# Two attention stages, each followed by a routed mixture of experts

A Trainium2 kernel in raw Bass, and a series of changes to it. Each change is traced through the code, then its result is given.

The kernel normalises 32 token tiles of 128 rows, runs two attention stages, and routes tokens through two banks of eight experts. The five queues are filled at build time by `Lane` objects, whose marks are counts on one semaphore per engine and whose waits name marks that are already queued. `Ring` hands out buffer slots and PSUM banks, asserts that a slot is free when taken, and makes the taker wait for the last readers' marks. The second attention is scheduled by a table: `at` enters each call under a step and a rank, and `run` emits the calls by step and then by rank. There, `c_qkv` and `c_low` fill `q_rows` and `k_rows`, `u_cols` transposes them, and `u_scores`, `u_exp`, `u_values` and `u_out` handle four heads at a time.

## The inputs

The reference program's inputs, by name, type and shape:

~~~text
L0_attn_x: float32 [8, 512, 256]
L0_attn_wq: float32 [64, 256]
L0_attn_wk: float32 [64, 256]
L0_attn_wv: float32 [64, 256]
L0_attn_wo: float32 [256, 64]
L0_ffn_gate_w: float32 [8, 256]
L0_ffn_wg: float32 [8, 256, 352]
L0_ffn_wu: float32 [8, 256, 352]
L0_ffn_wd: float32 [8, 352, 256]
L0_ffn_swg: float32 [256, 704]
L0_ffn_swu: float32 [256, 704]
L0_ffn_swd: float32 [704, 256]
L1_attn_Wq: float32 [256, 256]
L1_attn_bq: float32 [256]
L1_attn_Wk: float32 [256, 256]
L1_attn_bk: float32 [256]
L1_attn_Wv: float32 [256, 256]
L1_attn_bv: float32 [256]
L1_attn_Wp: float32 [256, 256]
L1_attn_bp: float32 [256]
L1_ffn_W1: float32 [8, 256, 1024]
L1_ffn_W2: float32 [8, 1024, 256]
L1_ffn_Wg: float32 [256, 8]
L1_ffn_bg: float32 [8]
~~~

## The kernel

This version passes the check below. Parts that the changes do not touch are left out, as marked.

~~~python
from contextlib import ExitStack
import concourse.bass as bass
from concourse import mybir
F32 = mybir.dt.float32
F32R = mybir.dt.float32r
BF16 = mybir.dt.bfloat16
I32 = mybir.dt.int32
ALU = mybir.AluOpType
ACT = mybir.ActivationFunctionType
AX = mybir.AxisListType
P = 128
B, N, E = 8, 512, 256
TPB = N // P
NT = B * TPB
EC = E // P
D0 = 64
NX = 8
TOP0, TOP1 = 2, 1
INTER = 352
SI = 704
HID = 1024
NBLK0 = NT * TOP0 + NX - 1
NBLK1 = NT * TOP1 + NX - 1
H, DH = 16, 16
G = 4
SLOT = 64
EPS = 1e-5
MASKED = -3.0e38
class Lane:
    def __init__(self, sem):
        self.sem, self.count, self.todo, self.seen = sem, 0, [], {}
    def wait(self, *marks):
        for sem, value in marks:
            if self.seen.get(sem.name, 0) < value:
                self.seen[sem.name] = value
                self.todo.append(lambda e, sem=sem, value=value: e.wait_ge(sem, value))
    def do(self, emit):
        self.todo.append(emit)
    def mark(self, emit):
        self.count += 1
        self.todo.append(lambda e: emit(e).then_inc(self.sem, 1))
        return (self.sem, self.count)
    def dma(self, channel, emit):
        channel[1] += 16
        self.todo.append(lambda e: emit(e).then_inc(channel[0], 16))
        return (channel[0], channel[1])
class Ring:
    def __init__(self, slots, readers=None):
        self.slots, self.readers, self.at = slots, {} if readers is None else readers, 0
        self.taken = set()
    def take(self, lane):
        slot = self.slots[self.at % len(self.slots)]
        self.at += 1
        assert slot not in self.taken, slot
        self.taken.add(slot)
        for part in slot if isinstance(slot, tuple) else (slot,):
            lane.wait(*self.readers.get(part, ()))
        return slot
    def give(self, slot, *marks):
        self.taken.remove(slot)
        for part in slot if isinstance(slot, tuple) else (slot,):
            self.readers[part] = marks
def pipeline(n, steps):
    for t in range(n + len(steps) - 1):
        for k in reversed(range(len(steps))):
            if 0 <= t - k < n:
                steps[k](t - k)
def build(nc, a, out):
    ctx = ExitStack()
    with ctx:
        def sb(name, shape, dt=F32):
            return ctx.enter_context(nc.sbuf_tensor(name, shape, dt))
        def sem(name):
            return ctx.enter_context(nc.semaphore(name))
        def channel(name):
            return [sem(name), 0]
        X = sb("X", [P, NT, E])
        ARENA = 32768
        arena_at = nc.sbuf_base
        arena = sb("arena", [P, ARENA])
        def over(name, word, shape, dt):
            return nc.alloc_sbuf_tensor_at(name, shape, dt, offset=arena_at + 4 * word)
# ... lines 83 to 115 left out
        normed = [nc.dram_tensor(f"normed{l}", [NT * P, E], F32, kind="Internal").ap() for l in range(2)]
        resid = nc.dram_tensor("resid", [NT * P, E], F32, kind="Internal").ap()
        results = nc.dram_tensor("results", [NBLK0 * P, E], F32, kind="Internal").ap()
        psum = ctx.enter_context(nc.psum_tensor("psum", [P, 8, 512], F32))
        bank_readers = {}
        def banks(slots):
            return Ring(slots, bank_readers)
# ... lines 123 to 135 left out
        def carve(t, at, *shape):
            n = 1
            for s in shape:
                n *= s
            v = t[:, at:at + n]
            names = "abcd"[:len(shape)]
            if len(shape) > 1:
                v = v.rearrange(f"p ({' '.join(names)}) -> p {' '.join(names)}",
                                **{k: s for k, s in zip(names, shape)})
            return v
        wu0 = carve(arena, 0, NX, EC, 2 * INTER)
        DC = 3
        IC = [P, P, INTER - 2 * P]
        wd0 = carve(arena, 11264, NX, DC, E)
        sgu = carve(arena, 17408, EC, 2, SI)
        SC = [P] * 5 + [SI - 5 * P]
# ... lines 152 to 164 left out
        made = pool.mark(lambda e: e.memset(ident[:, :], 0.0))
        pool.wait(made)
        k_ident = pool.mark(lambda e: e.affine_select(
            out=ident[:, :], in_=ident[:, :], compare_op=ALU.not_equal, fill=1.0, base=0,
# ... lines 169 to 171 left out
        made = pool.mark(lambda e: e.memset(before[:, :], 1.0))
        pool.wait(made)
        pool.do(lambda e: e.affine_select(out=before[:, :], in_=before[:, :], compare_op=ALU.is_gt, fill=0.0,
                                          base=0, pattern=[[1, P]], channel_multiplier=-1))
# ... lines 176 to 182 left out
        made = pool.mark(lambda e: e.iota(token_of[:, 0, 0:1], [[1, 1]], base=0, channel_multiplier=1))
        dve.wait(made)
        dve.do(lambda e: e.tensor_copy(row_no[:, :], token_of[:, 0, 0:1]))
        made = dve.mark(lambda e: e.memset(restart[:, :, :], 1.0))
        dve.wait(made)
        dve.do(lambda e: e.memset(restart[:, :, 0:1], 0.0))
        dve.do(lambda e: e.tensor_scalar(blk_first[:, :], blk_no[:, 0:NT], float(P), None, ALU.mult))
# ... lines 190 to 217 left out
        def norm_stats(b):
            for t in range(b * TPB, (b + 1) * TPB):
                tile_stats(t)
            norm_scale(b)
        def tile_stats(t):
            dve.wait(k_resid[t])
            k_stats[t] = dve.mark(lambda e: e.bn_stats(stats[:, t % (2 * TPB), :], X[:, t, :]))
        def norm_scale(b):
            ts = range(b * TPB, (b + 1) * TPB)
            dve.wait(k_stats[ts[-1]])
            for t in ts:
                m = dve.mark(lambda e, t=t: e.bn_aggr(mv[:, t, :], stats[:, t % (2 * TPB), :]))
            dve.wait(m)
            s = slice(b * TPB, (b + 1) * TPB)
            m = dve.mark(lambda e: e.tensor_scalar(veps[:, s], mv[:, s, 1], EPS, None, ALU.add))
            pool.wait(m)
            k_rstd[b] = pool.mark(lambda e: e.tensor_tensor(rstd[:, s], veps[:, s], minus_half[:, s], ALU.pow))
        def norm_apply(t, dst):
            dve.wait(k_rstd[t // TPB])
            return dve.mark(lambda e: e.tensor_scalar(dst, X[:, t, :], mv[:, t, 0:1], rstd[:, t:t + 1],
                                                      ALU.subtract, ALU.mult))
# ... lines 239 to 241 left out
        def norm_batch(b, ring):
            s = ring.take(dve)
            for t in range(TPB):
                m = norm_apply(b * TPB + t, xn[:, s, t, :])
            return s, m
        def keep_normed(l, b, s, k):
            sp.wait(k)
            return sp.dma(c_norm_out[s], lambda e: e.dma_start(
                normed[l].rearrange("(b t p) c -> p b t c", p=P, t=TPB)[:, b, :, :], xn[:, s, :, :]))
# ... lines 251 to 277 left out
        def a_norm(b):
            st[b]["xn"] = norm_batch(b, xn_ring)
        def a_turn(b):
            s, k = st[b]["xn"]
            xs = xnT_ring.take(act)
            dve.wait(*xnT_ring.readers.get(xs, ()))
            st[b]["xnT"] = xs, transpose_batch(s, k, xnT[:, xs, :, :], tr_banks, xn_ring)
        def a_qkv(b):
# ... lines 286 to 300 left out
            for c in range(EC):
                emit = lambda e, c=c: e.matmul(psum[0:D0, bq, :], w_q[:, c, :], xnT[:, xs, c, :],
                                               start=(c == 0), stop=(c == EC - 1))
                m = pe.mark(emit) if c else pe.do(emit)
            xnT_ring.give(xs, m)
            qs = qT_readers.take(dve)
# ... lines 307 to 310 left out
        def a_energy(b):
# ... lines 312 to 314 left out
            for t in range(TPB):
                emit = lambda e, t=t: e.matmul(psum[0:D0, bk, 0:D0], kv_sb[:, s, t, D0:2 * D0], kv_sb[:, s, t, 0:D0],
                                               start=(t == 0), stop=(t == TPB - 1))
                m = pe.mark(emit) if t == TPB - 1 else pe.do(emit)
            kv_readers.give(s, m)
            q = en_readers.take(act)
# ... lines 321 to 335 left out
        def a_out(b):
# ... lines 337 to 339 left out
            for h in range(TPB // 2):
                bk = a_banks.take(pe)
                for u in range(2):
                    t = 2 * h + u
                    emit = lambda e, t=t, u=u, bk=bk: e.matmul(
                        psum[:, bk, u * E:(u + 1) * E], qT_sb[0:D0, qs, t * P:(t + 1) * P], ew_sb[0:D0, s, :],
                        start=True, stop=True)
                    m = pe.mark(emit) if u else pe.do(emit)
                t0 = b * TPB + 2 * h
                dve.wait(m)
# ... lines 350 to 356 left out
        def gate(l, b, src, ks, ring):
            pe.wait(k_wa, *ks)
            bk = ring.take(pe)
            for t in range(TPB):
                for c in range(EC):
                    emit = lambda e, t=t, c=c: e.matmul(
                        psum[:, bk, t * NX:(t + 1) * NX], src[:, c, t * P:(t + 1) * P], w_gate[:, l, c, :],
                        start=(c == 0), stop=(c == EC - 1))
                    m = pe.mark(emit) if (t, c) == (TPB - 1, EC - 1) else pe.do(emit)
            dve.wait(m)
            k = dve.mark(lambda e: e.tensor_copy(
# ... lines 368 to 370 left out
        def m_norm(b):
            s, k = norm_batch(b, xn_ring)
            st[b]["xn2"] = s, k, keep_normed(0, b, s, k)
        def m_turn(b):
            s, k, kept = st[b]["xn2"]
            st[b]["kept"] = kept
            st[b]["xnT_all"] = transpose_batch(s, k, xnT_all[:, b, :, :], tr_banks, xn_ring, kept)
        def m_gate(b):
            st[b]["gate"] = gate(0, b, xnT_all[:, b, :, :], st[b]["xnT_all"], a_banks)[1]
        found = {}
        def route(l, k_logits, ring, at):
            top, nblk = (TOP0, TOP1)[l], (NBLK0, NBLK1)[l]
            names = ["lg", "sc", "eq", "cand", "hot0", "hot1", "tot", "incl", "slot"]
            v = {n: carve(work, at + 256 * i, NT, NX) for i, n in enumerate(names[:8])}
# ... lines 385 to 387 left out
            def step(emit):
                m = dve.mark(emit)
                dve.wait(m)
                return m
            dve.wait(k_logits, k_const, k_bias)
            if l == 0:
# ... lines 394 to 405 left out
                yield
            else:
                step(lambda e: e.tensor_tensor(v["sc"], logits[:, :, :], each(b_gate[:, :]), ALU.add))
                yield
# ... lines 410 to 424 left out
            if top == 2:
# ... lines 426 to 437 left out
                chosen = v["eq"]
            else:
                chosen = v["hot0"]
            pe.wait(k)
# ... lines 442 to 469 left out
            yield
            first = small[:, 10, 0:NX]
            step(lambda e: e.tensor_tensor(first, upto, n_x, ALU.subtract))
            yield
            step(lambda e: e.tensor_scalar(first, first, float(P), None, ALU.mult))
            yield
            step(lambda e: e.tensor_tensor(tot, tot, first.rearrange("p (x o) -> p x o", o=1).broadcast_to([P, NX, NT]),
                                           ALU.add))
            yield
            slot = carve(work, at + 256 * 7, NT, NX)
            k = step(lambda e: e.tensor_tensor(slot, rank, tot.rearrange("p x t -> p t x"), ALU.add))
            yield
            ring.give(k_bank, k)
            for j in range(top):
                step(lambda e, j=j: e.tensor_tensor(v["cand"], slot, v[f"hot{j}"], ALU.mult))
                yield
                step(lambda e: e.tensor_reduce(sm(11), v["cand"], AX.X, ALU.add))
                yield
                k_slot = step(lambda e, j=j: e.tensor_copy(slot_of[:, (0, TOP0)[l] + j, :], sm(11)))
                yield
            ends = carve(work, at, nblk, NX)
            step(lambda e: e.tensor_tensor(
                ends, blk_no[:, 0:nblk].rearrange("p (b o) -> p b o", o=1).broadcast_to([P, nblk, NX]),
                upto.rearrange("p (o x) -> p o x", o=1).broadcast_to([P, nblk, NX]), ALU.is_ge))
            yield
            which = carve(work, at + 256 * 3, nblk)
            step(lambda e: e.tensor_reduce(which, ends, AX.X, ALU.add))
            yield
            k_expert = step(lambda e: e.tensor_scalar(blk_expert[:, l, 0:nblk], which, float(NX - 1), None, ALU.min))
            yield
            found["slot", l], found["expert", l] = k_slot, k_expert
        def invert(l, ring, at, kept):
            top, nblk = (TOP0, TOP1)[l], (NBLK0, NBLK1)[l]
            CH = 4
            hot_r = [carve(work, at + i * CH * P // 2, CH * P // 2).bitcast(BF16)
                     .rearrange("p (t r) -> p t r", t=CH) for i in range(2)]
            at_b = at + CH * P
            nb = CH * 3 * nblk // 2
            hot_b = [carve(work, at_b + i * nb, nb).bitcast(BF16)
                     .rearrange("p (t k b) -> p t k b", t=CH, k=3) for i in range(2)]
            part = small[:, 0:4, :]
            bk = ring.take(pe)
            piece = Ring([0, 1])
            k_slot = found["slot", l]
            dve.wait(*kept)
            last = (top - 1, NT // CH - 1)
            for j in range(top):
                col = (0, TOP0)[l] + j
                dve.wait(k_slot)
                ints = [part[:, i, :].bitcast(I32) for i in range(2)]
                dve.do(lambda e, col=col: e.tensor_scalar(ints[0], slot_of[:, col, :], P - 1, None, ALU.bitwise_and))
                k = dve.mark(lambda e, col=col: e.tensor_scalar(ints[1], slot_of[:, col, :], P.bit_length() - 1, None,
                                                                ALU.arith_shift_right))
                dve.wait(k)
                k = dve.mark(lambda e: e.tensor_copy(part[:, 2:4, :], part[:, 0:2, :].bitcast(I32)))
                dve.wait(k)
                for q in range(NT // CH):
                    s = piece.take(dve)
                    ts = slice(q * CH, (q + 1) * CH)
                    spread = lambda v, n: v.rearrange("p (t o) -> p t o", o=1).broadcast_to([P, CH, n])
                    repeat = lambda v: v.rearrange("p (o n) -> p o n", o=1).broadcast_to([P, CH, v.shape[1]])
                    dve.do(lambda e, s=s, ts=ts: e.tensor_tensor(
                        hot_r[s], repeat(count[:, :]), spread(part[:, 2, ts], P), ALU.is_equal))
                    k = dve.mark(lambda e, s=s, ts=ts: e.tensor_tensor(
                        hot_b[s][:, :, 2, :], repeat(blk_no[:, 0:nblk]), spread(part[:, 3, ts], nblk), ALU.is_equal))
                    dve.wait(k)
                    kb = dve.mark(lambda e, s=s, ts=ts: e.tensor_tensor(
                        hot_b[s][:, :, 0, :], hot_b[s][:, :, 2, :], spread(count[:, ts], nblk), ALU.mult))
                    kc = dve.mark(lambda e, s=s: e.tensor_scalar(
                        hot_b[s][:, :, 1, :], hot_b[s][:, :, 2, :], row_no[:, 0:1], None, ALU.mult))
                    pe.wait(kc)
                    for t in range(CH):
                        first, final = (j, q, t) == (0, 0, 0), (j, q, t) == (*last, CH - 1)
                        emit = lambda e, s=s, t=t, first=first, final=final: e.matmul(
                            psum[:, bk, 0:3 * nblk], hot_r[s][:, t, :], hot_b[s][:, t, :, :].rearrange("p k b -> p (k b)"),
                            start=first, stop=final)
                        m = pe.mark(emit) if t == CH - 1 else pe.do(emit)
                    piece.give(s, m)
                    yield
            tile_no, row, taken = (psum[:, bk, i * nblk:(i + 1) * nblk] for i in range(3))
            f = [carve(work, at + i * P, nblk) for i in range(3)]
            dve.wait(m)
            k = dve.mark(lambda e: e.tensor_copy(f[0], row))
            dve.wait(k)
            k = dve.mark(lambda e: e.scalar_tensor_tensor(f[1], tile_no, float(P), f[0], ALU.mult, ALU.add))
            dve.wait(k)
            k_token = dve.mark(lambda e: e.tensor_copy(token_of[:, l, 0:nblk], f[1]))
            if l == 1:
                k = dve.mark(lambda e: e.scalar_tensor_tensor(f[2], taken, -float(2 * NT * P), f[1], ALU.mult, ALU.add))
# ... lines 559 to 569 left out
        NC = len(SC)
        sh = {}
        def s_up(b, c):
# ... lines 573 to 575 left out
            for u in range(2):
                for k in range(EC):
                    emit = lambda e, u=u, k=k: e.matmul(
                        psum[0:w, pair[u], :], sgu[:, k, u, c * P:c * P + w], xnT_all[:, b, k, :],
                        start=(k == 0), stop=(k == EC - 1))
                    m = pe.mark(emit) if k else pe.do(emit)
                if u == 0:
                    mg = m
# ... lines 584 to 592 left out
        def s_down(b, c):
# ... lines 594 to 599 left out
            for t in range(TPB):
                emit = lambda e, t=t: e.matmul(
                    psum[:, ys[t // 2], (t % 2) * E:(t % 2 + 1) * E], aT_s[0:w, q, t * P:(t + 1) * P], sdn[0:w, c, :],
                    start=(c == 0 and t % 2 == 0), stop=(c == NC - 1 and t % 2 == 1), skip_group_check=True)
                m = pe.mark(emit) if t == TPB - 1 else pe.do(emit)
            aT_ring.give(q, m)
            if c == NC - 1:
# ... lines 607 to 614 left out
        def run(todo):
            for step in sorted(todo):
                for _, f, args in sorted(todo[step], key=lambda x: x[0]):
                    f(*args)
        def at(todo, step, rank, f, *args):
            todo.setdefault(step, []).append((rank, f, args))
        def load_attention_weights():
            sp.wait(*[m for marks in qT_readers.readers.values() for m in marks])
            sp.dma(c_wc, lambda e: e.dma_start(w_qkv, a["wqkvT"].rearrange("(c p) n -> p c n", p=P)))
            found["wc"] = sp.dma(c_wc, lambda e: e.dma_start(w_p, a["wpT"].rearrange("(c p) n -> p c n", p=P)))
        def find_rows(l, k_gate, ring, at_route, at_invert, kept):
            yield from route(l, k_gate, ring, at_route)
            yield from invert(l, ring, at_invert, kept)
        finder = []
        def find_some(n):
            if not finder:
                finder.append(find_rows(0, st[B - 1]["gate"], a_banks, 2048, 0, [st[b]["kept"] for b in (B - 2, B - 1)]))
            for _ in range(n):
                next(finder[0], None)
        ab = {}
        A_STEPS = [norm_stats, a_norm, a_turn, a_qkv, a_energy, a_fold, a_out, norm_stats, m_norm, m_turn, m_gate]
        PACE, LEAD = 3, 11
# ... lines 637 to 650 left out
        def load_rows(l, b, ring, xs, k_all):
            s = ring.take(pool)
            pool.wait(*k_all)
            return s, pool.dma(c_rows[s], lambda e: e.indirect_dma_start(
                out=xs[:, s, :], out_offset=None, in_=normed[l],
                in_offset=bass.IndirectOffsetOnAxis(ap=token_of[:, l, b:b + 1], axis=0)))
        def turn_rows(s, k, xs, xsT, bring, tring, ring):
            pe.wait(k)
            bk = bring.take(pe)
            for c in range(EC):
                emit = lambda e, c=c: e.transpose(psum[:, bk, c * P:(c + 1) * P], xs[:, s, c * P:(c + 1) * P], ident[:, :])
                m = pe.mark(emit) if c else pe.do(emit)
            ring.give(s, m)
            q = tring.take(act)
# ... lines 665 to 668 left out
        def keep_result(b, bk, m, y, y_ring, bring):
            s = y_ring.take(dve)
            dve.wait(m)
            k = dve.mark(lambda e: e.tensor_copy(y[:, s, :], psum[:, bk, 0:E]))
            bring.give(bk, k)
            sp.wait(k)
            k = sp.dma(c_res[s], lambda e: e.dma_start(results[b * P:(b + 1) * P, :], y[:, s, :]))
            y_ring.give(s, k)
            return k
        def experts0():
# ... lines 679 to 688 left out
            def load(b):
                if b < 3:
                    pool.wait(k_resid[NT - 1])
                it[b]["xs"] = load_rows(0, b, rx, xs, all_normed)
            def turn(b):
                if b == 0:
                    act.wait(k_resid[NT - 1])
                it[b]["xsT"] = turn_rows(*it[b]["xs"], xs, xsT, t_banks, rt, rx)
# ... lines 697 to 700 left out
                def emit_up(e):
                    x = e.value_load(blk_expert[0:1, 0, b:b + 1], min_val=0, max_val=NX - 1)
                    for u in range(2):
                        for c in range(EC):
                            m = e.matmul(psum[:, pair[u], 0:INTER], xsT[:, q, c * P:(c + 1) * P],
                                         wu0[:, bass.ds(x, 1), c, u * INTER:(u + 1) * INTER],
                                         start=(c == 0), stop=(c == EC - 1))
                    return m
# ... lines 709 to 717 left out
            def turn_h(b):
# ... lines 719 to 721 left out
                for c in range(DC):
                    emit = lambda e, c=c: e.transpose(psum[0:IC[c], bk, c * P:(c + 1) * P],
                                                      hsil[:, s, c * P:c * P + IC[c]], ident[:, :])
                    m = pe.mark(emit) if c == DC - 1 else pe.do(emit)
                rh.give(s, m)
                q = ra.take(dve)
# ... lines 728 to 736 left out
                def emit_down(e):
                    x = e.value_load(blk_expert[0:1, 0, b:b + 1], min_val=0, max_val=NX - 1)
                    for c in range(DC):
                        m = e.matmul(psum[:, bk, 0:E], aT[0:IC[c], q, c * P:(c + 1) * P],
                                     wd0[0:IC[c], bass.ds(x, 1), c, :], start=(c == 0), stop=(c == DC - 1))
                    return m
# ... lines 743 to 745 left out
                k_done[b % 3] = keep_result(b, bk, m, y, ry, o_banks)
            pipeline(NBLK0, [load, lambda b: None, turn, up, turn_h, down])
            return list(k_done.values()), it[NBLK0 - 1]["done"]
        k_res0, k_experts0 = experts0()
        def fetch(t, j):
            s = got_ring.take(pool)
            pool.wait(*k_res0)
            k = pool.dma(c_gath[s], lambda e: e.indirect_dma_start(
                out=c_got[:, s, :], out_offset=None, in_=results,
                in_offset=bass.IndirectOffsetOnAxis(ap=slot_of[:, j, t:t + 1], axis=0)))
            got[t, j] = s, k
        def add_fetched(t, j):
            s, k = got[t, j]
            dve.wait(k, k_resid[t])
            k = dve.mark(lambda e: e.scalar_tensor_tensor(
                X[:, t, :], c_got[:, s, :], top_w[:, j, t:t + 1], X[:, t, :], ALU.mult, ALU.add))
            got_ring.give(s, k)
            k_resid[t] = k
        got, got_ring = {}, Ring([0, 1])
        ROWS_S, ROWS_T = 3 * DH, 3 * DH + 2
        NG = H // G
        q_rowsv = q_rows[:, :, :, :].rearrange("p s t (h f) -> p s t h f", f=SLOT)
        k_rowsv = k_rows[:, :, :].rearrange("p t (h f) -> p t h f", f=SLOT)
        v32 = carve(arena, 20480, 2, TPB, H, 2 * DH)
        pT = carve(arena, 24576, 4, G, 3 * P)
        qk = carve(work, 4096, 2, 2 * E)
        masked = carve(work, 5120, 2 * 3 * P // 2).bitcast(BF16).rearrange("p (s n) -> p s n", s=2)
        masked_ring = Ring([0, 1])
        oT = carve(work, 5632, N)
        o = carve(work, 6144, TPB, E)
        oT2 = carve(work, 7168, EC, N)
        mx = small[:, 0:4, :].rearrange("p a b -> p (a b)").rearrange("p (s t h) -> p s t h", s=2, t=TPB)
        rec = small[:, 4, 0:TPB * G].rearrange("p (t g) -> p t g", t=TPB)
        s_banks = banks([0, 1, 2, 3, 4, 5, 6])
        O_BANK = banks([7])
        qkv_ring, pT_ring = Ring([0, 1]), Ring([0, 1, 2, 3])
        q_ring, k_ring, v_ring = Ring([0, 1]), Ring([0]), Ring([0, 1])
        o_ring, oT_ring, oT2_ring, rec_ring = (Ring([0]) for _ in range(4))
        ct = [dict() for _ in range(B)]
        un = [dict() for _ in range(B * NG)]
        def window(i):
            return max(i - 1, 0) * P, min(i + 2, TPB) * P
        pool.wait(k_experts0)
        act.wait(k_experts0)
        dve.wait(k_experts0)
        pool.do(lambda e: e.memset(v32, 0.0))
        pool.do(lambda e: e.memset(q_rows[:, :, :, :].bitcast(F32), 0.0))
        k_pads = pool.mark(lambda e: e.memset(k_rows[:, :, :].bitcast(F32), 0.0))
        pool.wait(k_pads)
        pool.do(lambda e: e.memset(v32[:, :, :, :, DH:DH + 1], 1.0))
        k_pads = pool.mark(lambda e: e.memset(k_rowsv[:, :, :, ROWS_S:ROWS_T].bitcast(F32), 1.0))
        act.wait(k_pads)
        dve.wait(k_pads)
        def c_norm(b, *tiles):
            if tiles[0] == 0:
                ct[b]["xn_slot"] = xn_ring.take(dve)
            s = ct[b]["xn_slot"]
            for t in tiles:
                k = norm_apply(b * TPB + t, xn[:, s, t, :])
            ct[b]["xn"] = s, k
        def c_turn(b):
            s, k = ct[b]["xn"]
            pool.wait(k, k_bias)
            t0 = b * TPB
            kb = pool.mark(lambda e: e.tensor_tensor(
                X[:, t0:t0 + TPB, :], X[:, t0:t0 + TPB, :],
                b_p[:, :].rearrange("p (o c) -> p o c", o=1).broadcast_to([P, TPB, E]), ALU.add))
            for t in range(TPB):
                k_resid[t0 + t] = kb
            xs = xnT_ring.take(act)
            dve.wait(*xnT_ring.readers.get(xs, ()))
            ct[b]["xnT"] = xs, transpose_batch(s, k, xnT[:, xs, :, :], s_banks, xn_ring)
        def c_qkv(b, t):
            xs, ks = ct[b]["xnT"]
            pe.wait(k_wc, *ks)
            if t == 0:
                ct[b]["q"], ct[b]["k"], ct[b]["v"] = q_ring.take(act), k_ring.take(act), v_ring.take(dve)
                dve.wait(*q_ring.readers.get(ct[b]["q"], ()), *k_ring.readers.get(0, ()))
            qs, vs = ct[b]["q"], ct[b]["v"]
            bqk, bv = s_banks.take(pe), s_banks.take(pe)
            for bk, n0, n1 in ((bqk, 0, 2 * E), (bv, 2 * E, 3 * E)):
                for c in range(EC):
                    emit = lambda e, bk=bk, n0=n0, n1=n1, c=c: e.matmul(
                        psum[:, bk, 0:n1 - n0], xnT[:, xs, c, t * P:(t + 1) * P], w_qkv[:, c, n0:n1],
                        start=(c == 0), stop=(c == EC - 1))
                    m = pe.mark(emit) if c else pe.do(emit)
                if bk == bqk:
                    mqk = m
            if t == TPB - 1:
                xnT_ring.give(xs, m)
            s = qkv_ring.take(dve)
            dve.wait(mqk, k_bias)
            k = dve.mark(lambda e: e.tensor_tensor(qk[:, s, :], psum[:, bqk, :], b_qkv[:, 0:2 * E], ALU.add))
            s_banks.give(bqk, k)
            dve.wait(m)
            heads = lambda v: v.rearrange("p (h d) -> p h d", d=DH)
            kv_done = dve.mark(lambda e: e.tensor_tensor(
                v32[:, vs, t, :, 0:DH], heads(psum[:, bv, 0:E]), heads(b_qkv[:, 2 * E:3 * E]), ALU.add))
            s_banks.give(bv, kv_done)
            q_in, k_in = heads(qk[:, s, 0:E]), heads(qk[:, s, E:2 * E])
            parts = lambda v: v[:, :, 0:3 * DH].rearrange("p h (s d) -> p h s d", d=DH)
            twice = lambda v: v.rearrange("p h (o d) -> p h o d", o=1).broadcast_to([P, H, 2, DH])
            qv, kv = parts(q_rowsv[:, qs, t, :, :]), parts(k_rowsv[:, t, :, :])
            act.wait(k)
            act.do(lambda e: e.activation(qv[:, :, 0:3:2, :], twice(q_in), ACT.Copy))
# ... lines 851 to 853 left out
        def c_low(b, t):
            s, q_in, k_in, qv, kv, ka = ct[b]["hi", t]
            dve.wait(ka)
            dve.do(lambda e: e.tensor_tensor(qv[:, :, 1, :], q_in, qv[:, :, 0, :].bitcast(F32), ALU.subtract))
            kd = dve.mark(lambda e: e.tensor_tensor(kv[:, :, 2, :], k_in, kv[:, :, 0, :].bitcast(F32), ALU.subtract))
            qkv_ring.give(s, ka, kd)
            ct[b]["rows"] = ka, kd
        def rows_to_cols(src, p, dst, lane):
            bk = s_banks.take(pe)
            for t in range(TPB):
                emit = lambda e, t=t: e.transpose(psum[:, bk, t * P:(t + 1) * P], src(t).bitcast(F32), ident[:, :])
                m = pe.mark(emit) if t == TPB - 1 else pe.do(emit)
            lane.wait(m)
            if lane is act:
                k = act.mark(lambda e: e.activation(dst[:, p, :], psum[:, bk, :], ACT.Copy))
            else:
                k = dve.mark(lambda e: e.tensor_copy(dst[:, p, :], psum[:, bk, :]))
            s_banks.give(bk, k)
            return m, k
        def u_cols(u, of, i):
# ... lines 874 to 876 left out
            pe.wait(*ct[b]["rows"])
            lane = act if of == "k" else dve
            lane.wait(*cols_readers.get(g, ()))
            if of == "k":
                m, k = rows_to_cols(lambda t: k_rows[:, t, p * P:(p + 1) * P], p, kT, lane)
                if p == H // 2 - 1:
                    k_ring.give(ct[b]["k"], m)
            else:
                m, k = rows_to_cols(lambda t: q_rows[:, qs, t, p * P:(p + 1) * P], p, qT, lane)
            un[u].setdefault("cols", []).append(k)
        cols_readers = {}
        def u_scores(u, i, hd):
# ... lines 889 to 894 left out
            m = pe.mark(lambda e: e.matmul(
                psum[:, bk, 0:w], qT[r:r + ROWS_S, p, i * P:(i + 1) * P], kT[r:r + ROWS_S, p, lo:hi],
                start=True, stop=True))
            js = masked_ring.take(dve)
# ... lines 899 to 905 left out
        def u_maxima(u):
            b, g = divmod(u, NG)
            qs = ct[b]["q"]
            m_in = mx[:, b % 2, :, G * g:G * g + G]
            rows_of = q_rowsv[:, qs, :, G * g:G * g + G, :]
            dve.wait(un[u]["mx"])
            k = dve.mark(lambda e: e.tensor_scalar(rows_of[:, :, :, ROWS_S], m_in, -1.0, None, ALU.mult))
            dve.wait(k)
            k = dve.mark(lambda e: e.scalar_tensor_tensor(
                rows_of[:, :, :, ROWS_S + 1], m_in, -1.0, rows_of[:, :, :, ROWS_S].bitcast(F32), ALU.mult, ALU.subtract))
            un[u]["maxima"] = k
        def u_cols_again(u, i):
            b, g = divmod(u, NG)
            p = 2 * g + i
            qs = ct[b]["q"]
            pe.wait(un[u]["maxima"])
            m, k = rows_to_cols(lambda t: q_rows[:, qs, t, p * P:(p + 1) * P], p, qT, act)
            if p == H // 2 - 1:
                q_ring.give(qs, m)
            un[u].setdefault("cols2", []).append(k)
        def u_exp(u, j, hd):
            b, g = divmod(u, NG)
# ... lines 928 to 935 left out
            m = pe.mark(lambda e: e.matmul(
                psum[:, bk, 0:w], kT[r:r + ROWS_T, p, j * P:(j + 1) * P], qT[r:r + ROWS_T, p, lo:hi],
                start=True, stop=True))
            act.wait(m)
# ... lines 940 to 956 left out
        def u_values(u, j):
# ... lines 958 to 965 left out
            for hh in range(G):
                emit = lambda e, hh=hh: e.matmul(
                    psum[32 * hh:32 * hh + 32, bk, lo:hi], v32[:, vs, j, G * g + hh, :], pT[:, s, hh, 0:hi - lo],
                    start=(j == 0), stop=(j == TPB - 1), skip_group_check=True)
                m = pe.mark(emit) if hh == G - 1 else pe.do(emit)
            pT_ring.give(s, m)
            if j == TPB - 1:
# ... lines 973 to 979 left out
        def u_out(u):
# ... lines 981 to 983 left out
            for t in range(TPB):
                emit = lambda e, t=t: e.transpose(psum[:, bk, t * P:(t + 1) * P], oT[:, t * P:(t + 1) * P], ident[:, :])
                m = pe.mark(emit) if t == TPB - 1 else pe.do(emit)
            oT_ring.give(0, m)
            if g == 0:
# ... lines 989 to 991 left out
            dve.wait(m)
            k = dve.mark(lambda e: e.reciprocal(rec, v[:, :, :, DH]))
            dve.wait(k)
            k = dve.mark(lambda e: e.tensor_tensor(
                o[:, :, G * DH * g:G * DH * (g + 1)].rearrange("p t (h d) -> p t h d", h=G), v[:, :, :, 0:DH],
                rec.rearrange("p t (h i) -> p t h i", i=1).broadcast_to([P, TPB, G, DH]), ALU.mult))
            s_banks.give(bk, k)
            rec_ring.give(0, k)
            ct[b]["o"] = k
        def c_project(b, c):
# ... lines 1002 to 1005 left out
            for t in range(TPB):
                emit = lambda e, t=t: e.transpose(
                    psum[:, bk, t * P:(t + 1) * P], o[:, t, c * P:(c + 1) * P], ident[:, :])
                m = pe.mark(emit) if t == TPB - 1 else pe.do(emit)
            act.wait(m)
            k = act.mark(lambda e: e.activation(oT2[:, c, :], psum[:, bk, :], ACT.Copy))
# ... lines 1012 to 1015 left out
        def c_residual(b, half):
            pe.wait(ct[b]["oT2"])
            bk = s_banks.take(pe)
            for t in (2 * half, 2 * half + 1):
                for c in range(EC):
                    emit = lambda e, t=t, c=c: e.matmul(
                        psum[:, bk, (t % 2) * E:(t % 2 + 1) * E], oT2[:, c, t * P:(t + 1) * P], w_p[:, c, :],
                        start=(c == 0), stop=(c == EC - 1))
                    m = pe.mark(emit) if t % 2 and c else pe.do(emit)
            t0 = b * TPB + 2 * half
            dve.wait(m, k_resid[t0])
            k = dve.mark(lambda e: e.tensor_tensor(
                X[:, t0:t0 + 2, :].rearrange("p t c -> p (t c)"), X[:, t0:t0 + 2, :].rearrange("p t c -> p (t c)"),
                psum[:, bk, :], ALU.add))
            s_banks.give(bk, k)
            k_resid[t0] = k_resid[t0 + 1] = k
            if half == 0:
                return
            oT2_ring.give(0, m)
            ct[b]["projected"] = (m,)
            sp.wait(k)
            ct[b]["stored"] = sp.dma(c_resid, lambda e: e.dma_start(
                resid.rearrange("(b t p) c -> p b t c", p=P, t=TPB)[:, b, :, :], X[:, b * TPB:(b + 1) * TPB, :]))
        def d_norm(b, *tiles):
            c_norm(b, *tiles)
            if tiles[-1] == TPB - 1:
                s, k = ct[b]["xn"]
                ct[b]["xn4"] = s, k, keep_normed(1, b, s, k)
        def d_turn(b):
            s, k, ct[b]["kept"] = ct[b]["xn4"]
            xs = xnT_ring.take(act)
            dve.wait(*xnT_ring.readers.get(xs, ()))
            ct[b]["xnT4"] = xs, transpose_batch(s, k, xnT[:, xs, :, :], s_banks, xn_ring, ct[b]["kept"])
        def d_gate(b):
            xs, ks = ct[b]["xnT4"]
            m, ct[b]["gate"] = gate(1, b, xnT[:, xs, :, :], ks, s_banks)
            xnT_ring.give(xs, m)
        k_w = {}
        def load_expert(x):
            sp.wait(*arena_free(x))
            sp.dma(c_w1[x], lambda e: e.dma_start(w1[:, x, :, :], a["w1"][x].rearrange("(c p) n -> p c n", p=P)))
            k_w[x] = sp.dma(c_w1[x], lambda e: e.dma_start(w2[:, x, :, :], a["w2"][x].rearrange("(c p) n -> p c n", p=P)))
        def arena_free(x):
            if x < 2:
                return q_ring.readers[x]
            if x == 2:
                return k_ring.readers[0]
            if x in (3, 4):
                return cols_readers[NG - 1]
            return v_ring.readers[0] + v_ring.readers[1] + (ct[B - 1]["projected"] if x == NX - 1 else ())
        NU = B * NG
        cc = {}
        LOW = -2
        R_COLS, R_EXP, R_VAL, R_AGAIN, D_AGAIN, R_OUT, R_PROJ, D_PROJ, R_QKV = 0.7, 0.5, 2.8, 1.9, 1, 2.7, 1.7, 1, 2.6
        PRE = 4 * NG
        for b in range(B):
            s0 = (b - 1) * PRE - 1
            for i in range(TPB * TOP0):
                t, j = b * TPB + i // TOP0, i % TOP0
                at(cc, s0 - 1 + i, 9, fetch, t, j)
                at(cc, s0 + i, 8, add_fetched, t, j)
                if j == TOP0 - 1:
                    at(cc, s0 + i, 8.5, tile_stats, t)
            at(cc, s0 + 7, 9, norm_scale, b)
            at(cc, s0 + 8, 7, c_norm, b, 0, 1)
            at(cc, s0 + 9, 7, c_norm, b, 2, 3)
            at(cc, s0 + 10, 1.6, c_turn, b)
            for t in range(TPB):
                at(cc, s0 + 11 + t, R_QKV, c_qkv, b, t)
                at(cc, s0 + 12 + t, LOW, c_low, b, t)
        for u in range(NU):
            b, g = divmod(u, NG)
            for n, (of, i) in enumerate((("k", 0), ("k", 1), ("q", 0), ("q", 1))):
                at(cc, 4 * u - 2, n + R_COLS, u_cols, u, of, i)
            for i in range(TPB):
                for hd in range(G):
                    at(cc, 4 * u + i, hd, u_scores, u, i, hd)
                    at(cc, 4 * (u + 1) + i + 1, hd + R_EXP, u_exp, u, i, hd)
                at(cc, 4 * (u + 1) + i + 3, R_VAL, u_values, u, i)
            at(cc, 4 * (u + 1), -1, u_maxima, u)
            for i in range(2):
                at(cc, 4 * (u + 1), R_AGAIN + i * D_AGAIN, u_cols_again, u, i)
            at(cc, 4 * (u + 1) + 7, R_OUT, u_out, u)
            if g == NG - 1:
                s1 = 4 * (u + 1) + 8
                for c in range(EC):
                    at(cc, s1, R_PROJ + D_PROJ * c, c_project, b, c)
                for half in range(TPB // 2):
                    at(cc, s1 + 1, R_PROJ + D_PROJ * half, c_residual, b, half)
                for t in range(TPB):
                    at(cc, s1 + 1 + t // 2, 8, tile_stats, b * TPB + t)
                at(cc, s1 + 2, 9, norm_scale, b)
                at(cc, s1 + 3, 7, d_norm, b, 0, 1)
                at(cc, s1 + 4, 7, d_norm, b, 2, 3)
                at(cc, s1 + 5, 1.6, d_turn, b)
                at(cc, s1 + 5, 9, d_gate, b)
# ... lines 1112 to 1123 left out
        def experts1():
# ... lines 1125 to 1135 left out
            HC = HID // P
            def load(b):
                it[b]["xs"] = load_rows(1, b, rx, xs, kept)
            def load_residual(b):
                s = rr.take(pool)
                it[b]["xr"] = s, pool.dma(c_xrow[s], lambda e: e.indirect_dma_start(
                    out=xr[:, s, :], out_offset=None, in_=resid,
                    in_offset=bass.IndirectOffsetOnAxis(ap=token_of[:, 1, b:b + 1], axis=0)))
            def turn(b):
                it[b]["xsT"] = turn_rows(*it[b]["xs"], xs, xsT, x_banks, rt, rx)
# ... lines 1146 to 1149 left out
                def emit_up(e):
                    x = e.value_load(blk_expert[0:1, 1, b:b + 1], min_val=0, max_val=NX - 1)
                    for u in range(2):
                        for c in range(EC):
                            m = e.matmul(psum[:, pair[u], :], xsT[:, q, c * P:(c + 1) * P],
                                         w1[:, bass.ds(x, 1), c, u * N:(u + 1) * N],
                                         start=(c == 0), stop=(c == EC - 1))
                    return m
# ... lines 1158 to 1165 left out
            def turn_h(b):
# ... lines 1167 to 1169 left out
                for c in range(HC):
                    emit = lambda e, c=c: e.transpose(psum[:, pair[c // 4], (c % 4) * P:(c % 4 + 1) * P],
                                                      h[:, s, c * P:(c + 1) * P], ident[:, :])
                    m = pe.mark(emit) if c % 4 == 3 else pe.do(emit)
                    if c == 3:
                        m0 = m
# ... lines 1176 to 1187 left out
                def emit_down(e):
                    x = e.value_load(blk_expert[0:1, 1, b:b + 1], min_val=0, max_val=NX - 1)
                    for c in range(HC):
                        m = e.matmul(psum[:, bk, 0:E], hT[:, q, c * P:(c + 1) * P], w2[:, bass.ds(x, 1), c, :],
                                     start=(c == 0), stop=(c == HC - 1))
                    return m
# ... lines 1194 to 1211 left out
        def _(e):
            for f in pe.todo:
                f(e)
        @block.scalar
        def _(e):
            for f in act.todo:
                f(e)
        @block.vector
        def _(e):
            for f in dve.todo:
                f(e)
        @block.gpsimd
        def _(e):
            for f in pool.todo:
                f(e)
        @block.sync
        def _(e):
            for f in sp.todo:
                f(e)
def kernel(**inputs):
# ... lines 1232 to 1250 left out
    aps = {k[3:]: nc.dram_tensor(k, v.shape, mybir.dt.from_np(v.dtype), kind="ExternalInput").ap()
           for k, v in arrays.items()}
    out = nc.dram_tensor("out", arrays["in_x"].shape, F32, kind="ExternalOutput").ap()
# ... lines 1254 to 1256 left out
~~~

## The check

Each version is built for the chip and then run in the instruction-level simulator with its race detector on. The run must end, and the outputs must be finite and agree with the reference within bounds. A version can fail by a data race (a PSUM bank conflict among them), a semaphore race, a deadlock, NaN or inf, wrong values, a read of memory that it has not written, or a refusal by the build. The simulator fills memory that was never written with NaN and refuses most reads of bytes that still belong to an earlier tile.

## Change 1, to the kernel above

~~~diff
--- before.py
+++ after.py
@@ -513,6 +513,17 @@
             k_slot = found["slot", l]
             dve.wait(*kept)
             last = (top - 1, NT // CH - 1)
+            built, produced = [], []
+            def product(j, q, s, kc):
+                pe.wait(kc)
+                for t in range(CH):
+                    first, final = (j, q, t) == (0, 0, 0), (j, q, t) == (*last, CH - 1)
+                    emit = lambda e, t=t, first=first, final=final: e.matmul(
+                        psum[:, bk, 0:3 * nblk], hot_r[s][:, t, :], hot_b[s][:, t, :, :].rearrange("p k b -> p (k b)"),
+                        start=first, stop=final)
+                    m = pe.mark(emit) if t == CH - 1 else pe.do(emit)
+                piece.give(s, m)
+                produced.append(m)
             for j in range(top):
                 col = (0, TOP0)[l] + j
                 dve.wait(k_slot)
@@ -1065,8 +1076,8 @@
             return v_ring.readers[0] + v_ring.readers[1] + (ct[B - 1]["projected"] if x == NX - 1 else ())
         NU = B * NG
         cc = {}
-        LOW = -2
-        R_COLS, R_EXP, R_VAL, R_AGAIN, D_AGAIN, R_OUT, R_PROJ, D_PROJ, R_QKV = 0.7, 0.5, 2.8, 1.9, 1, 2.7, 1.7, 1, 2.6
+        LOW = 0.6
+        R_COLS, R_EXP, R_VAL, R_AGAIN, D_AGAIN, R_OUT, R_PROJ, D_PROJ, R_QKV = 1.7, 1.5, 1.8, 2.9, 1, 2.7, 1.7, 1, 3.6
         PRE = 4 * NG
         for b in range(B):
             s0 = (b - 1) * PRE - 1
~~~

This change adds two lists and a function `product` to `invert`, and gives `LOW` and five of the attention ranks, among them `R_COLS` and `R_QKV`, new values. Two things are to be checked: whether `c_low(b, 3)` is emitted before the first `u_cols` of batch `b` reads `ct[b]["rows"]`, and whether `u_cols` gives the one slot of `k_ring` back before `c_qkv` takes it for the next batch.

`c_low(b, t)` is entered at step `s0 + 12 + t`, with `s0 = (b - 1) * PRE - 1` and `PRE` equal to 16. `c_low(b, 3)` therefore falls in step 16b - 2 at rank 0.6. The `u_cols` calls of u = 4b are entered at `4 * u - 2`, the same step, at ranks 1.7, 2.7, 3.7 and 4.7. When the first `pe.wait(*ct[b]["rows"])` is queued, `ct[b]["rows"]` holds tile 3's `ka` and `kd`. The PSUM page of the Trainium skill gives ScalarE and VectorE strict FIFO queues, so these counts cover tiles 0 to 2 as well.

`k_ring` has one slot, returned at `p == H // 2 - 1`. That is the second "k" call of u = 4b + 3, in step 16b + 10 at rank 1 + 1.7 = 2.7. `c_qkv(b + 1, 0)` takes the slot in step 16b + 10 at rank 3.6. The assertion in `take` finds it free, and both `act` and `dve` wait on the returned mark. The other three ranks cannot reorder calls that depend on each other: `u_cols_again` of u stands in step 4u + 4, `u_exp` of u starts in step 4u + 5, and each `u_values` stands two steps after its `u_exp` calls. Defining `product` and two lists appends to no `todo`.

Verdict: it passes the check.

Result: the version passed the check.

## Change 2, to the kernel above

~~~diff
--- before.py
+++ after.py
@@ -1065,8 +1065,8 @@
             return v_ring.readers[0] + v_ring.readers[1] + (ct[B - 1]["projected"] if x == NX - 1 else ())
         NU = B * NG
         cc = {}
-        LOW = -2
-        R_COLS, R_EXP, R_VAL, R_AGAIN, D_AGAIN, R_OUT, R_PROJ, D_PROJ, R_QKV = 0.7, 0.5, 2.8, 1.9, 1, 2.7, 1.7, 1, 2.6
+        LOW = -0.5
+        R_COLS, R_EXP, R_VAL, R_AGAIN, D_AGAIN, R_OUT, R_PROJ, D_PROJ, R_QKV = 0.7, 0.5, 1.8, 1.9, 1, 2.7, 1.7, 1, 2.6
         PRE = 4 * NG
         for b in range(B):
             s0 = (b - 1) * PRE - 1
~~~

This change moves `c_low` from rank -2 to -0.5 and `u_values` from rank 2.8 to 1.8 within their steps. Two things are to be checked: whether each `u_values` is emitted after the `u_exp` calls that fill its `pT` slot and gives the slot back before `pT_ring` hands it out again, and whether `c_low(b, 3)` is emitted before the first `u_cols` of batch `b` reads `ct[b]["rows"]`.

Let n = 4u + j. The four `u_exp` calls of n are entered at step `4 * (u + 1) + i + 1`, which is n + 5, at ranks 0.5 to 3.5. `u_values` of n is entered at step n + 7, rank 1.8, two steps after them whatever its rank. It reads `pT[:, s, hh, 0:hi - lo]` for all four heads, so one slot of `pT_ring` serves one n. The ring has four slots, and n gets the one that n - 4 used. `u_values` of n - 4 returned that slot in step n + 3, before step n + 5. While `u_exp` of n runs, only n, n - 1 and n - 2 can hold slots, three of four.

`c_low(b, 3)` stands in step 16b - 2 at rank -0.5. The first `u_cols` of u = 4b stands in that step at rank 0.7, so `pe.wait(*ct[b]["rows"])` names tile 3's `ka` and `kd`. `c_low` of tiles 0 to 2 came in steps 16b - 5 to 16b - 3. Every tile that `rows_to_cols` transposes is covered.

Verdict: it passes the check.

Result: the version passed the check.

## Change 3, on top of change 2

~~~diff
--- before.py
+++ after.py
@@ -1065,7 +1065,7 @@
             return v_ring.readers[0] + v_ring.readers[1] + (ct[B - 1]["projected"] if x == NX - 1 else ())
         NU = B * NG
         cc = {}
-        LOW = -0.5
+        LOW = 1.2
         R_COLS, R_EXP, R_VAL, R_AGAIN, D_AGAIN, R_OUT, R_PROJ, D_PROJ, R_QKV = 0.7, 0.5, 1.8, 1.9, 1, 2.7, 1.7, 1, 2.6
         PRE = 4 * NG
         for b in range(B):
~~~

This change moves `c_low` from rank -0.5 to rank 1.2 within its step and leaves every other rank as it was. Two things are to be checked: whether `c_qkv` finds a free slot of `qkv_ring` at each take, given where `c_low` returns one, and whether every `u_cols` of batch `b` waits on marks that cover the writes of `c_low(b, 3)` to `q_rows` and `k_rows`.

`qkv_ring` has two slots. `c_qkv(b, t)` takes one in step 16b - 6 + t at rank 2.6, and `c_low(b, t)` returns it in step 16b - 5 + t at rank 1.2. The next `c_qkv` follows in that step at 2.6, so every take finds a free slot.

`c_low(b, 3)` falls in step 16b - 2 at rank 1.2. The `u_cols` calls of u = 4b fall there at 0.7, 1.7, 2.7 and 3.7, so the first, for "k" and i = 0, precedes it. `ct[b]["rows"]` then still holds the pair from `c_low(b, 2)`, and `pe.wait(*ct[b]["rows"])` asks only for tile 2's `ka` and `kd`.

`rows_to_cols` nevertheless transposes `k_rows` for t = 0 to 3. Tile 3's `ka` stands for ScalarE's copy queued by `c_qkv(b, 3)`, behind `act.wait(k)` on VectorE. The PE's tile 3 transpose can therefore read `k_rows` before that copy writes it: a data race. VectorE's write of `kv[:, :, 2, :]` is unordered too, but it waits for `ka` and so comes later.

Verdict: it fails with a data race.

Result: the version failed with a data race.

~~~text
RaceCondition: Single-core race (core 0)
WRITE(k_rows_50) without proper synchronization with prior op READ(k_rows_50) which is PE instruction #1674, but this WRITE is only synchronized with PE instructions through #1668.
Prior Instruction I-6577 :  PE Matmult out=[dt.float32@psum_set+1920:[[4096, 128], [1, 128]]] in=[dt.float32@ident_set:[[128, 128], [1, 128]], dt.float32@k_rows_50_set+3072:[[4096, 128], [1, 128]]] start_tensor_calc=True stop_tensor_calc=True is_transpose=True tile_size=(128, 128) tile_position=(0, 0)  update:S[s_pe]++1
Current Instruction I-16033 : ACT Activation out=[dt.float32r@k_rows_50_set+3072:[[4096, 128], [64, 16], [1, 32]]] in=[dt.float32@work_set+4864:[[8192, 128], [16, 16], [0, 2], [1, 16]], 0, 1, 0] func=ActivationFunctionType.Copy  update:S[s_act]++1
~~~
